# A change to a kernel

A Trainium2 kernel in Tile. Each change is traced through the code before it is run; then its result is given, and at the end why.

## The inputs

From the reference program:

~~~python
kernel_name = 'mk_gnn_resnorm_d2_gnn_r32_e9f945'
~~~

The reference program's inputs, by name, type and shape:

~~~text
x: float32 [3125, 128]
src: int32 [100000]
dst: int32 [100000]
edge_attr_16: float32 [100000, 16]
edge_weight: float32 [100000]
node_vec1: float32 [3125, 1]
L0_gnn_w_enc: float32 [128, 128]
L0_gnn_b_enc: float32 [128]
L0_gnn_g_enc: float32 [128]
L0_gnn_be_enc: float32 [128]
L0_gnn_w_time: float32 [32, 1]
L0_gnn_b_time: float32 [32]
L0_gnn_g_time: float32 [32]
L0_gnn_be_time: float32 [32]
L0_gnn_wm: float32 [2, 160, 320]
L0_gnn_bm: float32 [2, 160]
L0_gnn_gm: float32 [2, 160]
L0_gnn_bem: float32 [2, 160]
L0_gnn_wu: float32 [2, 160, 320]
L0_gnn_bu: float32 [2, 160]
L0_gnn_gu: float32 [2, 160]
L0_gnn_beu: float32 [2, 160]
L0_gnn_wg: float32 [2, 1, 160]
L0_gnn_bg: float32 [2, 1]
L0_gnn_w_out: float32 [128, 160]
L0_gnn_b_out: float32 [128]
L1_gnn_Wl: float32 [3, 128, 128]
L1_gnn_bl: float32 [3, 128]
L1_gnn_Wr: float32 [3, 128, 128]
L1_gnn_br: float32 [3, 128]
L1_gnn_We: float32 [3, 16, 128]
L1_gnn_att_w: float32 [3, 4, 32]
L1_gnn_bias: float32 [3, 128]
L1_gnn_gamma: float32 [3, 128]
L1_gnn_beta: float32 [3, 128]
L1_gnn_Wf: float32 [128, 128]
L1_gnn_bf: float32 [128]
~~~

## The kernel

This version passes the check below. Parts that the changes do not touch are left out, as marked.

~~~python
from contextlib import ExitStack, contextmanager
import numpy as np
import concourse.bass as bass
import concourse.tile as tile
from concourse import mybir
from concourse._compat import with_exitstack
F32 = mybir.dt.float32
BF = mybir.dt.bfloat16
I32 = mybir.dt.int32
AF = mybir.ActivationFunctionType
OP = mybir.AluOpType
AX = mybir.AxisListType
ET = mybir.EngineType
ds = bass.ds
N = 3125
K = 25
KD = K + 1
P = 125
ND = KD * P
E = 100000
EP = E + 128
J = 806
JM = 798
G = 6
NG, NGM = (J + G - 1) // G, JM // G
NHG, NHM = (J + 2) // 3, JM // 3
NB = 7
H = 128
D = 160
TD = 32
NH = 4
CH = 32
W1 = H + NH
SB = 3 * D
CG = 3
T = CG * G
AH0, AH1 = 8, 4
NEG = -1.0e30
PAD = 200.0
def chunk_times(chunks):
# ... lines 41 to 49 stand in the diff
    scat = {(g, i): at[g] + 6 + i * pace[g] / 6 for g in at for i in range(6)}
    add = {(g, i): scat[g, i] + pace[g] / 2 for g, i in scat}
    assert list(add.values()) == sorted(add.values())
    return b, at, scat, add
CHUNKS = [(g, g + CG - 1) for g in range(0, NGM - 4, CG)] + [(NGM - 4, NGM - 3), (NGM - 2,) * 2, (NGM - 1,) * 2]
TAIL = [(NGM, NG - 1)]
TAKES = [(1, 3, 9, 11), (1, 3, 9, 11, 17, 19), (1,)]
BANKS = (2, 2, 1)
def spaced(wanted, row, gap):
    starts = []
    for w in wanted:
        s = max(w, starts[-1] + gap if starts else 0)
        while any(sum(s + h - o in TAKES[row] for o in starts) >= BANKS[row] for h in TAKES[row]):
            s += 1
        starts.append(s)
    return starts
def points(summed, row):
    wanted, n = [], 0
    for d in range(K):
        tiles = min(JM, JM * ((d + 1) / K) ** 0.5 + 3)
        while summed(n) < tiles:
            n += 1
        wanted.append(n)
        if d in (10, 18):
            wanted.append(n + 4)
    starts = spaced(wanted, row, 1 if row == 2 else 5)
    return [(s, summed(s)) for s in starts]
ADDS = sorted(chunk_times(CHUNKS)[3].values())
POINTS = [points(lambda n: min(JM, 3 * (n - 3)), r) for r in range(2)]
POINTS.append(points(lambda n: sum(t < 6 * n for t in ADDS), 2))
def point_bounds():
    a = np.full((128, 3), -1.0, np.float32)
    for r, pts in enumerate(POINTS):
        assert len(pts) <= 128
        a[128 - len(pts):, r] = [j for _, j in pts]
    return a
V0 = [("b_enc", 128), ("g_enc", 128), ("be_enc", 128),
      ("w_time", 32), ("b_time", 32), ("g_time", 32), ("be_time", 32)]
for _l in range(2):
    V0 += [(f"{n}{_l}", D) for n in ("gm", "bem", "gu", "beu")]
NVB = sum(n for _, n in V0)
for _l in range(2):
    V0 += [(f"{n}{_l}", D) for n in ("bm", "bu")]
V0 += [("bg", 2), ("b_out", 128)]
V1 = []
for _i in range(3):
    V1 += [(f"{n}{_i}", 128) for n in ("bl", "br", "att")]
V1 += [("bf", 128)]
def offsets(v):
    o, d = 0, {}
    for n, s in v:
        d[n] = (o, s)
        o += s
    return d, o
O0, NV0 = offsets(V0)
O1, NV1 = offsets(V1)
def rows_bcast(ap, parts, offset, n):
    return bass.AP(tensor=ap.tensor, offset=ap.offset + offset, ap=[[0, parts], [1, n]])
@with_exitstack
def gnn_kernel(ctx: ExitStack, tc: tile.TileContext, x, src, dst, wgt, attr, nodev, bounds,
               vec0, vec1, cols1, w_enc, wm, wu, wg, w_out, wlr, we, wf, out):
    nc = tc.nc
    V, S, PE, PO = nc.vector, nc.scalar, nc.tensor, nc.gpsimd
    cp = ctx.enter_context(tc.tile_pool(name="consts", bufs=1))
    ctx.enter_context(tc.manual_schedule())
    cur = {}
    class Scratch:
        def tile(self, *a, **k):
            return cur["pool"].tile(*a, **k)
    @contextmanager
    def scratch(name):
        with tc.tile_pool(name=name, bufs=2, reuse_waits="tile") as p:
            old, cur["pool"] = cur.get("pool"), p
            yield p
            cur["pool"] = old
    sw = Scratch()
    def psum(name):
        return tc.tile_pool(name=name, bufs=1, space=bass.MemoryType.PSUM)
    def C(name, shape, dt=F32, pool=None):
        return (pool or cp).tile(shape, dt, name=name)
# ... lines 130 to 266 left out
    def at(a, q):
# ... lines 268 to 345 left out
    def branches(*pair):
# ... lines 347 to 349 left out
        def yes():
            with g as br:
                box.append(br)
# ... lines 353 to 482 left out
    with psum("pe0") as ps:
# ... lines 484 to 549 left out
        def t0(g):
# ... lines 551 to 590 left out
        pipe(NG3, [t0, t1, t2, t3, t4], {1: pre_points})
# ... lines 592 to 646 left out
    def tile_masks():
        c4 = sw.tile([128, 4, NB], F32, name="ends", bufs=1)
        for q, o in enumerate((128, 255, 127, 256)):
            nc.sync.dma_start(c4[:, q], bass.AP(tensor=keyrow.tensor, offset=keyrow.offset + o,
                                                ap=[[128, 128], [128 * 128, NB], [1, 1]]))
        t = sw.tile([128, 5, NB], F32, name="tmask", bufs=1)
        V.tensor_tensor(t[:, 0], c4[:, 0], c4[:, 2], op=OP.is_equal)
        V.tensor_copy(t[:, 1], t[:, 0])
        V.tensor_tensor(t[:, 3], c4[:, 1], c4[:, 3], op=OP.is_equal)
        V.tensor_tensor(t[:, 4], c4[:, 0], c4[:, 1], op=OP.is_equal)
# ... lines 657 to 661 left out
    def split_hops(key, d, full, view):
        def a(p, q):
            S.activation(at(view[:, :, 0], q(ET.Activation)), full(p), AF.Copy)
        def b(p, q):
            r = d["r", p] = sw.tile([P, D], F32, name="spl" + key)[:, :view.shape[-1]]
            V.tensor_tensor(r, full(p), at(view[:, :, 0], q(ET.DVE)), op=OP.subtract)
        def c(p, q):
            S.activation(at(view[:, :, 1], q(ET.Activation)), d["r", p], AF.Copy)
        def e(p, q):
            k = q(ET.DVE)
            V.tensor_tensor(at(view[:, :, 2], k), d.pop(("r", p)), at(view[:, :, 1], k), op=OP.subtract)
        return [a, b, c, e]
    def update_hops(l, ps):
# ... lines 675 to 679 left out
        def h0(p, q):
            k = q(ET.DVE)
            c = at(csw, k)
            if l == 0:
                t = sw.tile([P, 2], F32, name="pc0")
                ac = at(acc, k)
# ... lines 686 to 691 left out
            S.activation(hm[:, :D], at(hs, q(ET.Activation)), AF.Copy)
            m = sw.tile([P, D], F32, name="pm")
            V.scalar_tensor_tensor(m, v(f"bem{l}"), c[:, 1:2], at(acc, k)[:, :D], op0=OP.mult, op1=OP.add)
# ... lines 695 to 732 left out
        def h9(p, q):
            k = q(ET.DVE)
            hn = d["hn", p] = sw.tile([P, D], F32, name="phn", bufs=2)
            V.scalar_tensor_tensor(hn, d.pop(("z", p)), at(gate[:, l].unsqueeze(2), k), d.pop(("h", p))[:, :D],
# ... lines 737 to 742 left out
        def h11(p, q):
# ... lines 744 to 750 left out
            if l == 0:
                S.activation(at(hb, q(ET.Activation)), hn, AF.Copy)
        hops = [h0, h1, h2, h3, h4, h6, h7, h8, h9, h10, h11]
        if l == 0:
# ... lines 755 to 760 left out
            def h13(p, q):
# ... lines 762 to 767 left out
                S.activation(at(gate[:, 1].unsqueeze(2), q(ET.Activation)), t[:P, 2 * D:2 * D + 1], AF.Copy)
# ... lines 769 to 800 left out
        def g8(p, q):
# ... lines 802 to 804 left out
            S.activation(at(ha[:, :, :H], q(ET.Activation)), o, AF.Copy)
# ... lines 806 to 823 left out
    def edge_pass0(l):
# ... lines 825 to 889 left out
            scp[n] = ps.tile([P, 3, D + 2], F32, name="sc", bufs=2)
# ... lines 891 to 932 left out
        if l == 0:
# ... lines 934 to 951 left out
            for u in range(2 * NB):
                extra.setdefault(NHM - AH + u // 2, []).append(lambda u=u: pre_attr(u))
# ... lines 954 to 964 left out
        def steps(lo, hi, main):
# ... lines 966 to 1011 left out
        pts.rest(steps(0, NHM, True))
        left = nc.values_load(lt_i[l:l + 1, 0:1], min_val=0, max_val=1)
        with tc.If(left == 1):
            steps(NHM, NHG, False)
# ... lines 1016 to 1027 left out
    negs = C("negs", [1, 2 * NH * (T + 1)], pool=l1)
    V.memset(negs, NEG)
    vr1 = [C(f"vs{q}", [128, G, W1], pool=l1) for q in range(3)]
    def edge_pass1(li):
        AH = AH1
        with scratch(f"ew1{li}"), psum(f"pe1{li}") as ps:
# ... lines 1034 to 1051 left out
            def zmm(g, i):
                if i == 0:
                    zb[g] = []
                if i % 3 == 0:
                    zb[g].append(ps.tile([128, 3, W1], F32, name="z", bufs=3))
# ... lines 1057 to 1062 left out
            def score(g, b):
                c, s = part[g]
                n = len(tiles(g))
                if b == 0:
                    if s == 0:
                        AL[c] = sw.tile([128, NH * T], F32, name="AL", bufs=3)
# ... lines 1069 to 1077 left out
            def score_sum(g):
# ... lines 1079 to 1081 left out
                q = sw.tile([128, NH, G], F32, name="rs")
# ... lines 1083 to 1087 left out
            def nt(c):
                g0, g1 = span[c]
                return min(J, (g1 + 1) * G) - g0 * G
            def heads(a, c):
                return a[:, :NH * nt(c)].rearrange("p (h t) -> p h t", h=NH)
            def c_load(c):
# ... lines 1094 to 1096 left out
                for hd in range(NH):
                    nc.sync.dma_start(pn[hd * t:(hd + 1) * t], pens_d[:, j0:j0 + t].rearrange("q t e -> t q e"))
                cr = sw.tile([1, 4, T + 2], F32, name="crt", bufs=3)
                nc.sync.dma_start(cr[:, :, :t + 2], crow[:, j0:j0 + t + 2].unsqueeze(0))
                ch[c] = dict(pn=pn, cr=cr)
            def c_cut(c):
                t = nt(c)
                cr = ch[c]["cr"]
                pr = ch[c]["pr"] = sw.tile([1, 2, NH * (T + 1)], F32, name="pr", bufs=3)
                S.activation(pr.rearrange("p q t -> p (q t)"), negs, AF.Copy)
                S.activation(cut(pr, 0, t)[:, :, :t], cr[:, 3, :t].unsqueeze(1).to_broadcast([1, NH, t]), AF.Copy)
                S.activation(cut(pr, 1, t)[:, :, 1:], cr[:, 2, :t].unsqueeze(1).to_broadcast([1, NH, t]), AF.Copy)
            def cut(a, q, t):
                return a[:, q, :NH * (t + 1)].rearrange("p (h t) -> p h t", h=NH)
            def c0(c):
                R = NH * nt(c)
                d = ch[c]
                if c == len(CHUNKS) - 1:
                    d["mp"] = ps.tile([128, 512], F32, name="z", bufs=3)
                else:
                    d["mp"] = ps.tile([128, 512], F32, name="mc", bufs=1)
                PE.transpose(d["mp"][:R, 0:128], AL[c][:, :R], idf)
            def c1_(c):
                R = NH * nt(c)
                d = ch[c]
                d["L"] = sw.tile([128, 2, 128], F32, name="Lm")
                L = d["L"]
                V.tensor_tensor_scan(L[:R, 1], d["pn"][:R, 0], d["mp"][:R, 0:128], NEG, OP.add, OP.max)
                V.tensor_tensor_scan(L[:R, 0, ::-1], d["pn"][:R, 1, ::-1], L[:R, 1, ::-1], NEG, OP.add, OP.max)
            def c2(c):
                R = NH * nt(c)
                d = ch[c]
                for q, col in ((0, 0), (1, 127)):
                    PE.matmul(d["mp"][0:1, 128 + 128 * q:128 + 128 * q + R], d["L"][:R, 0, col:col + 1],
                              idf[:R, :R], start=True, stop=True)
            def c3(c):
                t = nt(c)
                R = NH * t
                d = ch[c]
                d["rw"] = rw = sw.tile([1, 2, NH * (T + 1)], F32, name="rw")
                d["sc"] = sw.tile([1, 2, NH * (T + 1)], F32, name="sc_")
                S.activation(cut(rw, 0, t)[:, :, t:], negs[:, :NH].unsqueeze(2), AF.Copy)
                S.activation(cut(rw, 0, t)[:, :, :t], d["mp"][0:1, 128:128 + R].rearrange("p (h t) -> p h t", h=NH),
                             AF.Copy)
                S.activation(cut(rw, 1, t)[:, :, 1:], d["mp"][0:1, 256:256 + R].rearrange("p (h t) -> p h t", h=NH),
                             AF.Copy)
                S.activation(cut(rw, 1, t)[:, :, 0:1],
                             negs[:, :NH].unsqueeze(2) if c == 0 else ch["carry"], AF.Copy)
            def c3s(c):
                t = nt(c)
                d = ch[c]
                cr, pr, rw, sc_ = d["cr"], d["pr"], d["rw"], d["sc"]
                cc = d["cc"] = sw.tile([1, 2, NH * T], F32, name="cc")
                W = NH * (t + 1)
                V.tensor_tensor_scan(sc_[:, 0, :W][:, ::-1], pr[:, 0, :W][:, ::-1], rw[:, 0, :W][:, ::-1], NEG,
                                     OP.add, OP.max)
                V.tensor_tensor_scan(sc_[:, 1, :W], pr[:, 1, :W], rw[:, 1, :W], NEG, OP.add, OP.max)
                V.tensor_tensor(heads(cc[:, 0], c), cut(sc_, 0, t)[:, :, 1:],
                                cr[:, 1, 1:t + 1].unsqueeze(1).to_broadcast([1, NH, t]), op=OP.add)
                V.tensor_tensor(heads(cc[:, 1], c), cut(sc_, 1, t)[:, :, :t],
                                cr[:, 1, :t].unsqueeze(1).to_broadcast([1, NH, t]), op=OP.add)
                ch["carry"] = cut(sc_, 1, t)[:, :, t:]
            def c4(c):
                R = NH * nt(c)
                d = ch[c]
                for q in range(2):
                    PE.matmul(d["mp"][:R, 384 + q:385 + q], d["cc"][:, q, :R], ones[0:1, 0:1], start=True, stop=True)
            def c5(c):
                R = NH * nt(c)
                d = ch[c]
                cs = sw.tile([128, 2], F32, name="ccs")
                S.activation(cs[:R], d["mp"][:R, 384:386], AF.Copy)
                L = d["L"]
                V.scalar_tensor_tensor(L[:R, 1], d["pn"][:R, 2], cs[:R, 1:2], L[:R, 0], op0=OP.add, op1=OP.max)
                V.scalar_tensor_tensor(L[:R, 0], d["pn"][:R, 3], cs[:R, 0:1], L[:R, 1], op0=OP.add, op1=OP.max)
            def c6(c):
                R = NH * nt(c)
                d = ch[c]
                PE.transpose(d["mp"][:, 0:R], d["L"][:R, 0], idf[:R, :R])
            def c7(c):
                t = nt(c)
                d = ch[c]
# ... lines 1179 to 1185 stand in the diff
                V.tensor_scalar(f, f, -1.0, d["cr"][:, 0, 0:1], op0=OP.add, op1=OP.mult)
            def c9(c):
                g0 = span[c][0]
                PE.matmul(sct(g0)[:, 3 * W1:3 * W1 + NH], sb[g0][0:1, 0, :], ch[c]["f"], start=True, stop=True)
            def c10(c):
                g0 = span[c][0]
                ch.pop(c)
                k = kreg(ET.DVE, g0 * G)
                f = scp[g0][0][:, 3 * W1:3 * W1 + NH]
                a = ac1[:, ds(k, 1), :H].rearrange("p k (h c) -> p (k h) c", c=CH)
                V.scalar_tensor_tensor(a, f.unsqueeze(2).to_broadcast([P, NH, CH]), 1.0, a, op0=OP.add, op1=OP.mult)
                a = ac1[:, ds(k, 1), H:]
                V.scalar_tensor_tensor(a, f.unsqueeze(1), 1.0, a, op0=OP.add, op1=OP.mult)
            def prob(g):
                c, s = part[g]
                n = len(tiles(g))
                v = vr1[g % 3]
                S.activation(v[:, :n, H:].rearrange("p t h -> p h t"), heads(DM[c], c)[:, :, s * G:s * G + n], AF.Exp)
            def weigh(g):
                n = len(tiles(g))
                v = vr1[g % 3]
                (PO if g >= NGM - 6 and g % 2 else V).tensor_tensor(
                    v[:, :n, :H].rearrange("p t (h c) -> p t h c", c=CH),
                    gt.pop(g)[:, :n, :H].rearrange("p t (h c) -> p t h c", c=CH),
                    v[:, :n, H:].unsqueeze(3).to_broadcast([128, n, NH, CH]), op=OP.mult)
            def strans(g):
                n = len(tiles(g))
                sp = ps.tile([128, G, 128], BF, name="sp", bufs=1)
                o = oh.pop(g)
                for i in range(n):
                    PE.transpose(sp[:, i, :], o[:, i, :], idb)
                sb[g] = sw.tile([128, G, P], F32, name="S1", bufs=3)
                S.activation(sb[g][:, :n], sp[:, :n, :P], AF.Copy)
            def sct(g):
                t = ps.tile([P, 3 * W1 + NH], F32, name="sc", bufs=2)
                scp.setdefault(g, []).append(t)
                return t
            def scatter(g, i):
                if i == 3 or (i == 0 and g not in scp):
                    sct(g)
                PE.matmul(scp[g][-1][:, i % 3 * W1:(i % 3 + 1) * W1], sb[g][:, i, :], vr1[g % 3][:, i, :],
                          start=True, stop=True)
            def add(g, i):
                a = ac1[:, ds(kreg(ET.DVE, g * G + i), 1), :]
                V.tensor_tensor(a, scp[g][i // 3][:, i % 3 * W1:(i % 3 + 1) * W1].unsqueeze(1), a, op=OP.add)
            o_ = {}
            def p0(p, q):
                k = q(ET.DVE)
                rd = sw.tile([P, NH], F32, name="rd")
                ac = at(ac1, k)
                V.tensor_scalar(rd, ac[:, H:], 1e-16, None, op0=OP.add)
                V.reciprocal(rd, rd)
                o_[p] = sw.tile([P, NH, CH], F32, name="o1")
                V.tensor_tensor(o_[p], ac[:, :H].rearrange("p (h c) -> p h c", c=CH),
                                rd.unsqueeze(2).to_broadcast([P, NH, CH]), op=OP.mult)
            def p1(p, q):
                t = ps.tile([128, P], F32, name="ms", bufs=1)
                PE.transpose(t, o_[p].rearrange("p h c -> p (h c)"), idf[:P, :P])
                o_[p] = t
            def p2(p, q):
                S.activation(at(oT.rearrange("f (k p) -> f k p", p=P), q(ET.Activation)), o_.pop(p), AF.Identity,
                             bias=c1[:, 3 * li:3 * li + 1])
            def p3(p, q):
                k = q(ET.DVE)
                V.bn_stats(at(bst, k), at(oT.rearrange("f (k p) -> f k p", p=P), k))
            hops = [p0, p1, p2, p3]
            pts = Points(2, hops, [s for s, _ in POINTS[2]], tile_of(2))
            part = {g: (c, g - g0) for c, (g0, g1) in enumerate(CHUNKS + TAIL) for g in range(g0, g1 + 1)}
            span = CHUNKS + TAIL
            def stream(chunks, main):
                ev = []
                def emit(t, order, f, *a):
                    ev.append((t, order, len(ev), f, a))
                lo, hi = chunks[0][0], chunks[-1][1] + 1
                b, weights, scat, adds = chunk_times(chunks)
# ... lines 1261 to 1269 stand in the diff
                    if g >= lo + AH:
                        emit(6 * (g - AH), 0, gather, g)
                        emit(6 * (g - AH), 0, rows, g)
                    if g > lo:
                        emit(6 * (g - 1), 0, onehot, g)
                    emit(weights[g], 5, prob, g)
                    emit(weights[g], 5, strans, g)
                    emit(weights[g] + 3, 7, weigh, g)
                    for i in range(len(tiles(g))):
                        emit(6 * g + i, 3, zmm, g, i)
                        emit(scat[g, i], 4, scatter, g, i)
                        emit(adds[g, i], 8, add, g, i)
                    emit(6 * g + 3, 9, score, g, 0)
                    emit(6 * g + 6, 6, score, g, 1)
                    emit(6 * g + 6, 6, score_sum, g)
                last = int(max(adds.values())) // 6 + 1
                if main:
                    for s in range(last + 1):
                        emit(6 * s, 0.5, pts.step, s)
                for g in range(lo, min(lo + AH, hi)):
                    gather(g)
                    rows(g)
                onehot(lo)
                for _, _, _, f, a in sorted(ev, key=lambda e: e[:3]):
                    f(*a)
                return last + 1
            pts.rest(stream(CHUNKS, True))
            left = nc.values_load(lt_i[2:3, 0:1], min_val=0, max_val=1)
            with tc.If(left == 1):
                stream(TAIL, False)
                every = Points(2, hops, [2 * k for k in range(K)], lambda engine, p: p)
                every.rest(0)
            regs.clear()
    def node_update1(i):
        with scratch(f"nw1{i}"), psum(f"pn1{i}") as ps:
            if i < 2:
                PO.memset(acc, 0.0)
            mu = sw.tile([128, 6], F32, name="mu")
            V.bn_aggr(mu[:, 0:2], bst[:, :K])
            S.activation(mu[:, 2:3], mu[:, 1:2], AF.Sqrt, bias=eps)
            V.reciprocal(mu[:, 2:3], mu[:, 2:3])
            V.tensor_tensor(mu[:, 3:4], mu[:, 2:3], c1[:, 3 * i + 1:3 * i + 2], op=OP.mult)
            V.tensor_scalar(mu[:, 4:5], mu[:, 0:1], mu[:, 3:4], -1.0, op0=OP.mult, op1=OP.mult)
            V.tensor_tensor(mu[:, 5:6], mu[:, 4:5], c1[:, 3 * i + 2:3 * i + 3], op=OP.add)
            d = {}
            def cols(g):
                return oT[:, 3 * P * g:min(N, 3 * P * (g + 1))]
            def n0(g):
                S.activation(cols(g), cols(g), AF.Identity, scale=mu[:, 3:4], bias=mu[:, 5:6])
            def n1(g):
                V.scalar_tensor_tensor(cols(g), cols(g), 0.02, cols(g), op0=OP.mult, op1=OP.max)
            if i < 2:
                def mm(g, s):
                    p = ps.tile([128, 3, W1], F32, name="tb", bufs=4)
                    for q, k in enumerate(ks(g)):
                        PE.matmul(p[:P, q], oT[:, k * P:(k + 1) * P], wl[i + 1][:, s], start=True, stop=True)
                    d["p", g] = p
                def add(g, s, name):
                    m = len(ks(g))
                    f = d["f", g] = sw.tile([P, 3, W1], F32, name=name, bufs=5)
                    V.tensor_tensor(f[:, :m], d.pop(("p", g))[:P, :m],
                                    blr[i + 1][:P, s].unsqueeze(1).to_broadcast([P, m, W1]), op=OP.add)
                def n2(g):
                    mm(g, 0)
                def n3(g):
                    kk = ks(g)
                    add(g, 0, "fl")
                    (nc.sync if g % 2 else nc.scalar).dma_start(
                        tabL[i + 1].rearrange("(k p) f -> p k f", p=P)[:, kk[0]:kk[0] + len(kk)],
                        d.pop(("f", g))[:, :len(kk)])
                def t0(g):
                    mm(g, 1)
                def t1(g):
                    add(g, 1, "fr")
                def t2(g):
                    kk = ks(g)
                    S.activation(b31v[:, kk[0]:kk[0] + len(kk), 0], d["f", g][:, :len(kk)], AF.Copy)
                def t3(g):
                    kk = ks(g)
                    f = d["f", g][:, :len(kk)]
# ... lines 1350 to 1359 left out
                pipe(NG3, [t0, t1, t2, t3, t4, t5])
# ... lines 1361 to 1467 left out
def layout(i):
# ... lines 1469 to 1473 left out
    for n, s in V0:
        if n in ("bg", "b_out", "w_time") or "_" in n:
            vec0.append(g(n).reshape(-1))
        else:
            vec0.append(g(n[:-1])[int(n[-1])].reshape(-1))
# ... lines 1479 to 1501 left out
~~~

## The check

Each version is built for the chip and then run in the instruction-level simulator with its race detector on. The run must end, and the outputs must be finite and agree with the reference within bounds. A version can fail by a data race, a semaphore race, a deadlock, NaN or inf, wrong values, a read of memory that it has not written, or a refusal by the build. The simulator fills memory that was never written with NaN and refuses most reads of bytes that still belong to an earlier tile. Tile gives a tile its slot at its first write; tiles of one tag take their slots in the order in which the code first writes them, while other ready work may be reordered; a deadlock over slots is found when the kernel is built.

## Change 1, to the kernel above

~~~diff
--- before.py
+++ after.py
@@ -41,9 +41,12 @@
     end = 6 * (chunks[-1][1] + 1)
     b, at, pace = [], {}, {}
     for g0, g1 in chunks:
-        b.append(max(6 * (g1 + 1) + 3, b[-1] + 9 if b and g1 < chunks[-1][1] else 0))
+        late = g1 >= chunks[-1][1] - 4
+        steps = (0, 1, 2, 3, 3, 5, 6, 7, 8) if late else (0, 1, 4, 5, 6, 9, 10, 13, 14)
+        t0 = max(6 * (g1 + 1) + 3, b[-1][-1] + 1 if b and g1 < chunks[-1][1] else 0)
+        b.append([t0 + t for t in steps])
         for g in range(g0, g1 + 1):
-            at[g] = b[-1] + 9
+            at[g] = b[-1][-1] + 1
             if g - 1 in at:
                 at[g] = max(at[g], at[g - 1] + (3 if pace[g - 1] == 3 else 6 if at[g - 1] + 6 < end else 7))
             pace[g] = 6 if at[g] < end else 3
@@ -1179,7 +1182,7 @@
                 DM[c] = sw.tile([128, NH * T], F32, name="DM", bufs=3)
                 m = heads(d["mp"], c)
                 V.tensor_tensor(heads(DM[c], c), heads(AL.pop(c), c), m, op=OP.subtract)
-                f = d["f"] = sw.tile([1, NH], F32, name="ff1")
+                f = d["f"] = sw.tile([1, NH], F32, name="ff1", bufs=4)
                 V.tensor_tensor(f.unsqueeze(2), cut(d["rw"], 1, t)[:, :, 0:1], m[0:1, :, 0:1], op=OP.subtract)
                 V.tensor_scalar(f, f, 0.0, None, op0=OP.min)
                 S.activation(f, f, AF.Exp)
@@ -1261,9 +1264,9 @@
                 for q, cg in enumerate(chunks):
                     c = span.index(cg)
                     emit(6 * cg[0], 1, c_load, c)
-                    emit(b[q] - 6, 1, c_cut, c)
-                    for f, t in ((c0, 0), (c1_, 1), (c2, 2), (c3, 3), (c3s, 3), (c4, 5), (c5, 6), (c6, 7), (c7, 8)):
-                        emit(b[q] + t, 2, f, c)
+                    emit(b[q][0] - 6, 1, c_cut, c)
+                    for f, t in zip((c0, c1_, c2, c3, c3s, c4, c5, c6, c7), b[q]):
+                        emit(t, 2, f, c)
                     emit(scat[cg[0], 0], 2, c9, c)
                     emit(adds[cg[0], 0], 2, c10, c)
                 for g in range(lo, hi):
~~~

### Trace

1. The hunks, in order.
- `chunk_times`: `b` becomes a list of nine times per chunk. Chunks with `g1 < last - 4` use steps (0,1,4,5,6,9,10,13,14), and late ones keep the old steps. `at[g]` becomes `b[-1][-1] + 1`. This moves `prob`, `strans`, `weigh`, `scatter`, `add`, `c9`, `c10`, and through `ADDS` also `POINTS[2]` and the bounds.
- `c7`: tag `ff1` goes from the pool's 2 slots to `bufs=4`, each `[1, 4]` fp32.
- `stream`: `c_cut` and `c0`..`c7` are emitted at the new times. Tags touched include `mc`, `z`, `AL`, `DM`, `Lm`, `rw`, `sc_`, `cc`, `pr`, `crt`, `S1` and `sc`; besides these there are the tiles of `vr1` and those behind `gt`, `oh` and `pn`.

2. Constants. NGM = 798 // 6 = 133 and NG = 811 // 6 = 135. `range(0, 129, 3)` gives 43 chunks, (0,2) to (126,128), followed by (129,130), (131,131) and (132,132). TAIL is (133,134). `end` = 798. A chunk is late when `g1 >= 128`, so c = 0..41 are stretched and c = 42..45 are not. TAIL is late and has one chunk, so its times are as before.

3. Times for a stretched chunk c.
- t0 = 6(3c+3)+3 = 18c+21. The other term of the `max` is 18(c-1)+21+14+1 = 18c+18, which is smaller, so t0 is unchanged.
- `c7` moves from 18c+29 to 18c+35.
- `at[3c]` moves from 18c+30 to 18c+36, with `at[3c+1]` = 18c+42 and `at[3c+2]` = 18c+48. The next chunk starts at 18c+54, which equals `at[g-1]+6`.
- So `at[g]` = 6g+36, one group later than the old 6g+30: g = 0 gives 36 and g = 60 gives 396.

4. Times at the end.
- c = 41: t0 = 759, `c7` at 773, at = 774, 780, 786.
- c = 42: t0 = max(777, 774) = 777 and `c7` at 785. `at[126]` = max(786, 786+6) = 792, pace 6. `at[127]` = 792+7 = 799 because 798 < 798 is false, pace 3. `at[128]` = 802.
- c = 43: t0 = max(789, 786) = 789, `c7` at 797, at = 805, 808.
- c = 44: t0 = max(795, 798) = 798, `c7` at 806, at = 811.
- c = 45: t0 = 801, `c7` at 809, at = 814.
- Does the sort assertion hold? The adds of g = 126 run from 798+3 = 801 to 806. Those of g = 127 start at 805+1.5 = 806.5. Pace-3 groups span 2.5 and are 3 apart. The list stays sorted.

5. PSUM `mc`, `bufs=1`. It is written first by `c0` at t0 and read last by `c7` at t0+14. The next `c0` comes at t0+18. At the end, chunk 42 ends at 785 before 789, and chunk 43 ends at 797 before 798. Chunk 45 takes tag `z` (`c == len(CHUNKS) - 1`) at 801, after the last `score` at 798. Each allocation follows the previous release in code order.

6. `ff1`. It is written in `c7` and read by `c9` at `scat[g0,0]` = `at[g0]+6`. For stretched chunks it lives from 18c+35 to 18c+42. At the end the lifetimes are 785–798, 797–811, 806–817 and 809–820. At 809 three tiles are live, which 4 slots hold.

7. `DM`, `bufs=3`, lives from `c7` to the last `prob`: 785–802, 797–808, 806–811 and 809–814. At most three are live at 809, since chunk 43 ended at 808 and leaves two plus none older. The count is in fact two at 809 and three nowhere, well inside the slots.

8. `AL`, `bufs=3`. It is first written by `score(3c, 0)` at 18c+3 and popped in `c7` at 18c+35. The tile of c+2 is written at 18c+39, so two are live. At the end, chunk 42 lives 759–785, 43 lives 777–797, 44 lives 789–806 and 45 lives 795–809. At 795 chunks 43, 44 and 45 make three, as with the old times of `c7`, which are the same numbers for late chunks.

9. The row tiles.
- `crt`, `bufs=3`, is loaded at 18c and last read in `c7` at 18c+35. The load of c+2 is at 18c+36. At the end, `c_load(45)` at 792 needs chunk 42's slot, released at 785.
- `pr` lives from 18c+15 to `c3s` at 18c+27.
- `ch["carry"]` is set in `c3s(c)` at 18c+27 and read by `c3(c+1)` at 18c+44, before `c3s(c+1)` at 18c+45 overwrites the name. `sc_` of c+1 takes the second slot.
- For 44 and 45, `c3s(44)` at 801 precedes `c3(45)` at 804. `Lm`, `rw` and `cc` see two overlapping chunks only there, in 2 slots.
- `pn` is last read in `c5` at 18c+31, before the load of c+2 at 18c+36. Its allocation line is left out.

10. `vr1[g % 3]`. `prob(g)` writes it at `at[g]`, and `scatter(g, 5)` reads it at `at[g]+11`. `prob(g+3)` comes at `at[g]+18`. At the end, g = 126 is read until 803 and `prob(129)` is at 805. For g = 125, the last read is at 797 and `prob(128)` is at 802. For g = 127, the last read is at 807.5 and `prob(130)` is at 808, a margin of 0.5. `S1` with `bufs=3` follows the same times, so both stay in order.

11. PSUM `sc`, `bufs=2`, two tiles a group. With pace 6, tile 0 is written at `at+6` and last read by `add(g, 2)` at `at+11`; the next group's tile 0 comes at `at+12`. For g = 126, tile 1 is written at 801 and read until 806, while g = 127's tile 0 comes at 805 in the slot freed at 803. Its tile 1 comes at 806.5, after 806. With pace 3, tile 0 is read until `s+2.5`, and the next tile 0 comes at `s+3`. `c10` has order 2 and runs before `add(g0, 0)` with order 8.

12. Does the later `at[g]` overrun the tiles behind `oh` and `gt`?
- `onehot(g)` is emitted at 6(g-1), and `o = oh.pop(g)` in `strans` moves from 6g+30 to 6g+36. In the passing code `onehot(g+6)` at 6g+30 (order 0) precedes `strans(g)` (order 5), so 7 tiles are live. After the change 8 are live.
- `gather(g)` is emitted at 6(g-4), and `gt.pop(g)` in `weigh` moves from 6g+33 to 6g+39. Gathers g..g+9 (10 tiles) were live, and now g..g+10 (11 tiles) are.
- At the old end, `at[126..132]` was 786, 792, 799, 802, 805, 808, 811. The last `onehot` is at 786 and the last `gather` at 768, so the old peak never exceeded 7 and 10.
- The diff raises no slot count for these tags. Their allocation lines are left out, so the `bufs` cannot be read.
- With exactly 7 slots, `onehot(g+7)` needs the slot that `strans(g)` frees, emitted just after it under `tc.manual_schedule()`. That closes a cycle if `strans(g)`, or work ahead of it on PE, waits for something that stands behind the blocked writer on the writer's queue.
- With exactly 10 slots, `gather(g+10)` at 6g+36 waits on `weigh(g)` at 6g+39, which needs `prob(g)` and `c7`. Whether that closes a cycle depends on the queue of the gather, which is also left out.

13. The points. `ADDS` feeds both `POINTS[2]` and `point_bounds`, so steps and bounds move together. There are 27 points, under the limit of 128. `summed(n)` counts adds before 6n, and `pts.step` at 6s is emitted after them.

14. Weighing. Every printed tag keeps allocation after release, and no printed read moves ahead of its writer. The open risk is a slot deadlock at build on the unseen `oh` or `gt` tags, each holding one more tile; the printed lines do not establish it. The riskiest printed access is `prob(130)` writing `vr1[1]` at 808, closed by `scat[g, i] = at[g] + 6 + i * pace[g] / 6`, which puts the last read at 807.5. The forecast is a pass, with deadlock as the main alternative.

Verdict before the run: it passes the check (chance of passing: 62 in 100).

### Result

The version passed the check.

## Why change 1 passed

A near version deadlocked:

~~~text
DeadlockException: Deadlock detected!
Tile ff1_65218 (needed by I-65219, InstTensorTensor from kernel.py::1186) is waiting for a slot of tag 'ff1' (without tag= or offset=, a tile's tag is its name) of pool 'ew10' (bufs=2); all of that tag's slots are held by ff1_65016, ff1_65170.
Tile sc_65225 (needed by I-65226, InstMatmult from kernel.py::1229) is waiting for a slot of tag 'sc' (without tag= or offset=, a tile's tag is its name) of pool 'pe10' (bufs=2); all of that tag's slots are held by sc_65179, sc_65200.
If the tiles on a line above must be live at the same time, raise bufs= for their tag or give some of them another tag.
  line 1501, in kernel: with tile.TileContext(nc) as tc:
~~~

From that version to this one:

~~~diff
--- before.py
+++ after.py
@@ -1183,5 +1183,5 @@
                 m = heads(d["mp"], c)
                 V.tensor_tensor(heads(DM[c], c), heads(AL.pop(c), c), m, op=OP.subtract)
-                f = d["f"] = sw.tile([1, NH], F32, name="ff1")
+                f = d["f"] = sw.tile([1, NH], F32, name="ff1", bufs=4)
                 V.tensor_tensor(f.unsqueeze(2), cut(d["rw"], 1, t)[:, :, 0:1], m[0:1, :, 0:1], op=OP.subtract)
                 V.tensor_scalar(f, f, 0.0, None, op0=OP.min)
~~~

The tightest place is tag `ff1` at the end of the main stream. Each tile is first written in `c7` and last read by `c9` at `scat[g0, 0]` = `at[g0] + 6`. The change pushes `at[g]` later, while the late chunks keep the old steps. Chunks 42 to 45 therefore hold `ff1` over 785–798, 797–811, 806–817 and 809–820, so three tiles are live at 809.

`sw.tile([1, NH], F32, name="ff1", bufs=4)` covers that count. In the kernel before the change, the lifetimes were 785–792, 797–808, 806–814 and 809–817. Chunk 43's `c9` at 808 came before chunk 45's `c7` at 809, so two slots sufficed.

The near version has the new times with the pool's `bufs=2`. Its message shows `ff1_65218` waiting while `ff1_65016` and `ff1_65170` hold both slots; these are likely chunks 45, 43 and 44. The rule comes from the message: tiles of one tag that must be live together need that many slots.

The `sc` line is likely the other half of the cycle. Line 1229 is the matmul in `scatter`, likely `scatter(128, 3)`, which takes a new `sc` tile at 809.5. The slot it needs is freed by `add(127, 5)` at 809 (order 8), which is emitted on VectorE after the blocked `c7` write at 809 (order 2). `c9(43)` at 811, the last reader of the oldest `ff1` tile, is emitted on TensorE behind that matmul. The build finds this deadlock, so no program reaches a chip.

The trace in hindsight. Step 6 decided it: three `ff1` tiles are live at 809, and four slots hold them.

Step 7 is right in "two at 809 and three nowhere": chunks 42 to 45 hold `DM` over 785–802, 797–808, 806–811 and 809–814. Its earlier words "At most three are live at 809" overstate the count, which is two.

Step 9 is false in counting `cc` among the tags that overlap for chunks 44 and 45. Chunk 44's `cc` is last read by `c4` at 803, before `c3s(45)` writes the next one at 804.

Steps 9 and 12 rested on left-out allocation lines for `pn`, `oh` and `gt`. The pass settles that the longer lifetimes close no slot deadlock on these tags. It does not show that their `bufs` reach the 8 tiles counted for `oh` and the 11 counted for `gt`.

Step 14 named `prob(130)` on `vr1` as the riskiest access. The near version's run points to `ff1` instead.

To carry over. When a change to a hand-emitted schedule delays the last reader of a tile, recount the live tiles of each tag against its `bufs`, above all at the end of the stream where chunks are packed closer. Under `tc.manual_schedule()`, a writer that waits for a slot also blocks the later instructions on its engine that free the slots of other tags.
